# A change to a kernel

A Trainium2 kernel in Tile for eight cores. Each change is traced through the code before it is run; then its result is given, and at the end why.

## The reference

~~~python
import numpy as np
import jax
import jax.numpy as jnp
def _softmax(x, axis=-1):
    return jax.nn.softmax(x, axis=axis)
def _gelu(x):
    return jax.nn.gelu(x, approximate=True)
def _silu(x):
    return jax.nn.silu(x)
def _sigmoid(x):
    return jax.nn.sigmoid(x)
def _layernorm(x, axis=-1, eps=1e-05):
    m = jnp.mean(x, axis=axis, keepdims=True)
    v = jnp.var(x, axis=axis, keepdims=True)
    return (x - m) / jnp.sqrt(v + eps)
def _scatter_add(tgt, idx, src, axis=0):
    return tgt.at[idx].add(src)
def _segment_sum(src, seg, n):
    return jax.ops.segment_sum(src, seg, n)
kernel_name = 'mk_xattn_ffn_d1_seqx_r2_4f4bd9'
def setup_float32(seed: int=0):
    np.random.seed(seed)
    _w = jnp.asarray
    def _rec_inputs():
        import jax
        import jax.numpy as jnp
        _rk = jax.random.key(0)
        x = -0.000125 + 0.9999 * jax.random.normal(jax.random.fold_in(_rk, 1), (8, 512, 2048), jnp.float32)
        _lenS = 512 - jax.random.randint(jax.random.fold_in(_rk, 7), (8,), 0, max(1, 512 // 4) + 1, jnp.int32)
        _lenS2 = 512 - jax.random.randint(jax.random.fold_in(_rk, 8), (8,), 0, max(1, 512 // 4) + 1, jnp.int32)
        _ctx_4096P = jax.random.normal(jax.random.fold_in(_rk, 11), (8, 16, 2048), jnp.float32)
        _ctx_4096c = jax.random.dirichlet(jax.random.fold_in(_rk, 511), 0.3 * jnp.ones((16,), jnp.float32), (8, 512))
        _ctx_4096t = jnp.einsum('bsk,bkd->bsd', _ctx_4096c, _ctx_4096P)
        _ctx_4096t = _ctx_4096t * jax.lax.rsqrt(jnp.mean(jnp.square(_ctx_4096t)) + 1e-12) * 0.953939
        ctx_4096 = -1.52775e-05 + 0.999936 * (_ctx_4096t + 0.3 * jax.random.normal(jax.random.fold_in(_rk, 611), (8, 512, 2048), jnp.float32))
        return (x, ctx_4096)
    x, ctx_4096 = _rec_inputs()
    def _L0_xattn_setup():
        import jax, jax.numpy as jnp
        import numpy as np
        H = 8
        C = 2
        def _autocorrelation(Q, K, V):
            B, L, D = Q.shape
            d = D // H
            q = Q.reshape(B, L, H, d).transpose(0, 2, 1, 3)
            k = K.reshape(B, L, H, d).transpose(0, 2, 1, 3)
            v = V.reshape(B, L, H, d).transpose(0, 2, 1, 3)
            qf = jnp.fft.fft(q, axis=2)
            kf = jnp.fft.fft(k, axis=2)
            corr = jnp.fft.ifft(qf * jnp.conj(kf), axis=2).real
            topk = int(C * np.log(L))
            w, idx = jax.lax.top_k(corr.transpose(0, 1, 3, 2), topk)
            w = jax.nn.softmax(w, axis=-1)
            pos = jnp.arange(L)[:, None]
            out = jnp.zeros_like(v)
            for i in range(topk):
                g = jnp.minimum(idx[:, :, None, :, i] + pos, L - 1)
                out = out + w[:, :, None, :, i] * jnp.take_along_axis(v, g, axis=2)
            return out.transpose(0, 2, 1, 3).reshape(B, L, D)
        key = jax.random.key(0)
        k1, k2, k3 = jax.random.split(key, 3)
        B, L, D = (16, 256, 2048)
        Q = jax.random.normal(k1, (B, L, D), dtype=jnp.float32)
        K = jax.random.normal(k2, (B, L, D), dtype=jnp.float32)
        V = jax.random.normal(k3, (B, L, D), dtype=jnp.float32)
        return {'Q': Q, 'K': K, 'V': V}
    _L0_xattn_all = _L0_xattn_setup()
    _L0_xattn_in = {k: v for k, v in _L0_xattn_all.items() if k in ()}
    del _L0_xattn_all
    def _L0_ffn_setup():
        import jax, jax.numpy as jnp
        import numpy as np
        IN_F = 2048
        OUT_F = 2048
        RANK = 8
        NUM_EXPERTS = 64
        TOP_K = 16
        ROUTER_DIM = 16
        ALPHA = 32
        SCALING = ALPHA / TOP_K
        BOTTLENECK = NUM_EXPERTS * RANK
        key = jax.random.key(0)
        ks = jax.random.split(key, 5)
        x = jax.random.normal(ks[0], (4, 2048, IN_F), dtype=jnp.float32)
        bound_a = float(np.sqrt(6.0 / IN_F))
        A_w = jax.random.uniform(ks[1], (BOTTLENECK, IN_F), jnp.float32, -bound_a, bound_a)
        B_w = jax.random.normal(ks[2], (OUT_F, BOTTLENECK), dtype=jnp.float32) * 0.02
        Wq_w = jax.random.normal(ks[3], (ROUTER_DIM, IN_F), dtype=jnp.float32) * 0.02
        keys = jax.random.normal(ks[4], (NUM_EXPERTS, ROUTER_DIM), dtype=jnp.float32) * 0.01
        return {'x': x, 'A_w': A_w, 'B_w': B_w, 'Wq_w': Wq_w, 'keys': keys}
    _L0_ffn_all = _L0_ffn_setup()
    _L0_ffn_in = {k: v for k, v in _L0_ffn_all.items() if k in ('A_w', 'B_w', 'Wq_w', 'keys')}
    del _L0_ffn_all
    return {'x': x, 'ctx_4096': ctx_4096, 'L0_ffn_A_w': _L0_ffn_in['A_w'], 'L0_ffn_B_w': _L0_ffn_in['B_w'], 'L0_ffn_Wq_w': _L0_ffn_in['Wq_w'], 'L0_ffn_keys': _L0_ffn_in['keys']}
def reference_float32(x, ctx_4096, L0_ffn_A_w, L0_ffn_B_w, L0_ffn_Wq_w, L0_ffn_keys):
    import jax
    import jax.numpy as jnp
    def _L0_xattn_ref(Q, K, V):
        import jax, jax.numpy as jnp
        import numpy as np
        H = 8
        C = 2
        def _autocorrelation(Q, K, V):
            B, L, D = Q.shape
            d = D // H
            q = Q.reshape(B, L, H, d).transpose(0, 2, 1, 3)
            k = K.reshape(B, L, H, d).transpose(0, 2, 1, 3)
            v = V.reshape(B, L, H, d).transpose(0, 2, 1, 3)
            qf = jnp.fft.fft(q, axis=2)
            kf = jnp.fft.fft(k, axis=2)
            corr = jnp.fft.ifft(qf * jnp.conj(kf), axis=2).real
            topk = int(C * np.log(L))
            w, idx = jax.lax.top_k(corr.transpose(0, 1, 3, 2), topk)
            w = jax.nn.softmax(w, axis=-1)
            pos = jnp.arange(L)[:, None]
            out = jnp.zeros_like(v)
            for i in range(topk):
                g = jnp.minimum(idx[:, :, None, :, i] + pos, L - 1)
                out = out + w[:, :, None, :, i] * jnp.take_along_axis(v, g, axis=2)
            return out.transpose(0, 2, 1, 3).reshape(B, L, D)
        return _autocorrelation(Q, K, V)
    def _L0_ffn_ref(x, A_w, B_w, Wq_w, keys):
        import jax, jax.numpy as jnp
        import numpy as np
        IN_F = 2048
        OUT_F = 2048
        RANK = 8
        NUM_EXPERTS = 64
        TOP_K = 16
        ROUTER_DIM = 16
        ALPHA = 32
        SCALING = ALPHA / TOP_K
        BOTTLENECK = NUM_EXPERTS * RANK
        q = jnp.einsum('bsd,rd->bsr', x, Wq_w)
        scores = jnp.einsum('bsr,er->bse', q, keys)
        top_vals, top_idx = jax.lax.top_k(scores, TOP_K)
        top_w = jax.nn.softmax(top_vals, axis=-1)
        gate = jnp.sum(jax.nn.one_hot(top_idx, NUM_EXPERTS, dtype=top_w.dtype) * top_w[..., None], axis=-2)
        z = jnp.einsum('bsd,nd->bsn', x, A_w)
        z = z.reshape(*z.shape[:-1], NUM_EXPERTS, RANK)
        z_gated = (z * gate[..., None]).reshape(*z.shape[:-2], BOTTLENECK)
        out = jnp.einsum('bsn,on->bso', z_gated, B_w) * SCALING
        return out
    x = x + _L0_xattn_ref(_layernorm(x, axis=-1), ctx_4096, ctx_4096)
    x = x + _L0_ffn_ref(_layernorm(x, axis=-1), L0_ffn_A_w, L0_ffn_B_w, L0_ffn_Wq_w, L0_ffn_keys)
    return x
_drawn_inputs = setup_float32
def setup_float32(seed=0):
    import zlib
    import numpy as np
    out = dict(_drawn_inputs(seed))
    spreads = {}
    factors = {}
    for name, (base, spread) in spreads.items():
        noise = np.random.default_rng([zlib.crc32(name.encode()), seed]).standard_normal(out[name].shape)
        drawn = base * np.exp(spread * noise) if base else spread * noise
        out[name] = jnp.asarray(drawn.astype(out[name].dtype))
    for name, factor in factors.items():
        out[name] = (out[name] * factor).astype(out[name].dtype)
    return out
def setup_inputs():
    return {k: jnp.asarray(v).astype(jnp.bfloat16) for k, v in setup_float32(0).items()}
def reference(**inputs):
    out = reference_float32(**{k: v.astype(jnp.float32) for k, v in inputs.items()})
    return jax.tree.map(lambda v: v.astype(jnp.bfloat16), out)
~~~

## The kernel

This version passes the check below.

~~~python
import contextlib
import ml_dtypes
import numpy as np
import concourse.bass as bass
import concourse.tile as tile
from concourse import mybir
from concourse.replica_groups import get_dma_mask_from_physical
from concourse.libnrt import PhysicalAddress, logical_to_physical_core_id
F32 = mybir.dt.float32
I32 = mybir.dt.int32
F16 = mybir.dt.float16
BF16 = mybir.dt.bfloat16
ACT = mybir.ActivationFunctionType
ALU = mybir.AluOpType
AX = mybir.AxisListType
N = 512
D = 2048
CH = ((0, 256), (512, 512), (1024, 512), (1536, 512), (256, 256))
NCH = len(CH)
RSC = 64.0
def input_shard_spec():
    return {
        "x": (("core_a", "core_b", "hbm"), None, None),
        "ctx_4096": (("core_a", "core_b", "hbm"), None, None),
    }
def _mats():
    j = np.arange(256)
    f = np.arange(256)
    th0 = 2 * np.pi * f / N
    fs = f.astype(np.float64)
    fs[0] = 256
    ths = 2 * np.pi * fs / N
    th1 = 2 * np.pi * (f + 0.5) / N
    fwd = np.stack(
        [
            np.cos(np.outer(j + 0.5, th0)),
            np.sin(np.outer(j + 0.5, ths)),
            np.cos(np.outer(j + 0.5, th1)),
            np.sin(np.outer(j + 0.5, th1)),
        ]
    )
    cn = -2 * fwd[2].sum(0)
    c0 = np.zeros(256)
    c0[0] = 512
    tau = np.concatenate([np.arange(255, -1, -1), np.arange(256, N)]) - 1.0
    ir = 2 * np.cos(np.outer(th0, tau))
    ir[0] = 1
    ii = -2 * np.sin(np.outer(ths, tau))
    ii[0] = -np.cos(np.pi * tau)
    ic = np.concatenate([ir, ii]) * 1024 / N
    u = 256.0 - np.arange(256)
    w = 32 / (2 * N)
    a1 = 2 * np.cos(np.outer(th0, u))
    a1[0] = 1
    a2 = -2 * np.sin(np.outer(th1, u))
    b1 = -2 * np.sin(np.outer(ths, u))
    b1[0] = 0
    b2 = 2 * np.cos(np.outer(th1, u))
    b1[:, 0] = 0
    b2[:, 0] = 0
    ny = np.cos(np.pi * u)
    fwd = fwd.reshape(4, 2, 128, 256).transpose(2, 0, 1, 3)
    ic = ic.reshape(4, 128, N).transpose(1, 0, 2)
    inv = np.stack([np.concatenate([a1, a2]), np.concatenate([b1, b2])]) * w
    inv = inv.reshape(2, 4, 128, 256).transpose(2, 0, 1, 3)
    rows = np.concatenate([c0, cn, ny * w])[None]
    eye = np.eye(128)
    sq = np.stack([eye, -eye], axis=1)
    sqb = np.stack([eye, eye[::-1]], axis=1)
    h = np.float16
    return (
        np.ascontiguousarray(fwd).astype(h),
        np.ascontiguousarray(ic).astype(h),
        np.ascontiguousarray(inv).astype(h),
        rows.astype(h),
        np.ascontiguousarray(sq).astype(h),
        np.ascontiguousarray(sqb).astype(ml_dtypes.bfloat16),
    )
def kernel(tc, ins, outs):
    nc = tc.nc
    x, ctx = ins["x"], ins["ctx_4096"]
    Aw, Bw, Wq, keys = (ins["L0_ffn_" + k] for k in ("A_w", "B_w", "Wq_w", "keys"))
    out = outs[0]
    V, S, T, G, Y_ = nc.vector, nc.scalar, nc.tensor, nc.gpsimd, nc.sync
    pid = Y_.partition_id()
    h_fwd, h_ic, h_inv, h_rows, h_sq, h_sqb = [nc.inline_tensor(m, name=f"cmat{i}") for i, m in enumerate(_mats())]
    with tc.sbuf_pool(name="cst", bufs=1) as cst:
        rows = cst.tile([1, 768], F16, name="rows")
        sq = cst.tile([128, 2, 128], F16, name="sq")
        sqb = cst.tile([128, 2, 128], BF16, name="sqb")
        x1 = cst.tile([128, 4, D], BF16, name="x1")
        RT = cst.tile([128, 16, 65], F16, name="RT")
        keysn = cst.tile([64, 16], BF16, name="keysn")
        keysT = cst.tile([16, 64], F16, name="keysT")
        st1 = cst.tile([128, 4, 4, 6], F32, name="st1")
        xT = cst.tile([128, 4, 16, 129], BF16, name="xT")
        avg = cst.tile([128, 128], F16, name="avg")
        am = cst.tile([128, 64], F16, name="am")
        mv1 = cst.tile([128, 4, 2], F32, name="mv1")
        mh = cst.tile([128, 4], F32, name="mh")
        rs1 = cst.tile([128, 4], F32, name="rs1")
        nb1 = cst.tile([128, 4], F32, name="nb1")
        Ib, Jb = sqb[:, 0], sqb[:, 1]
        phf = tc.sbuf_pool(name="phf", bufs=1, side="right")
        pf = phf.__enter__()
        ph1 = tc.sbuf_pool(name="ph1", bufs=1)
        p1 = ph1.__enter__()
        fwd = p1.tile([128, 4, 2, 256], F16, name="fwd")
        ic = p1.tile([128, 4, N], F16, name="ic")
        inv = p1.tile([128, 2, 4, 256], F16, name="inv")
        v511 = p1.tile([1, D], BF16, name="v511")
        cxt = []
        ci = cst.tile([128, 8], I32, name="ci")
        ci2 = cst.tile([128, 16], I32, name="ci2")
        xi = cst.tile([128, 2], I32, name="xi")
        G.iota(xi[:], pattern=[[-128, 2]], base=255, channel_multiplier=-1)
        G.iota(ci2[:], pattern=[[-1024, 2], [1, 8]], base=2032, channel_multiplier=-8)
        G.iota(ci[:], pattern=[[-512, 2], [1, 4]], base=1016, channel_multiplier=-4)
        def gather(dst, src, idx):
            G.indirect_dma_start(out=dst, out_offset=None, in_=src, in_offset=bass.IndirectOffsetOnAxis(ap=idx, axis=0))
        def load_ctx(c):
            c0, w = CH[c]
            t = pf.tile([128, 4, w], BF16, name="cx", bufs=2)
            src = ctx[0].rearrange("t (c w) -> (t c) w", w=w)
            idx, per = (ci, 4) if w == 512 else (ci2, 8)
            for a in range(2):
                n = 128 - a
                j = a * per + c0 // w
                gather(t[0:n, a], src, idx[0:n, j : j + 1])
            Y_.dma_start(out=t[127:128, 1], in_=ctx[0, 511:512, c0 : c0 + w])
            Y_.dma_start(out=t[:, 2:4], in_=ctx[0, 255:511, c0 : c0 + w].rearrange("(a p) c -> p a c", p=128))
            return t
        xmq = pf.tile([128, 2, D], BF16, name="xmq")
        Y_.dma_start(out=xmq[:, 0], in_=x[0, 256:384, :])
        Y_.dma_start(out=xmq[:, 1], in_=x[0, 384:512, :])
        gather(x1[:, 0], x[0], xi[:, 0:1])
        cxt.append(load_ctx(0))
        gather(x1[:, 1], x[0], xi[:, 1:2])
        Y_.dma_start(out=rows[:], in_=h_rows[:, :])
        Y_.dma_start(out=v511[:], in_=ctx[0, 511:512, :])
        Y_.dma_start(out=keysn[:], in_=keys[:, :])
        Y_.dma_start(out=sq[:], in_=h_sq[:, :, :])
        for o in range(2):
            Y_.dma_start(out=fwd[:, 2 * o : 2 * o + 2], in_=h_fwd[:, 2 * o : 2 * o + 2])
        cxt.append(load_ctx(1))
        Y_.dma_start(out=ic[:], in_=h_ic[:, :, :])
        Y_.dma_start(out=inv[:], in_=h_inv[:, :, :, :])
        Y_.dma_start(out=x1[0:1, 2], in_=x[0, 511:512, :])
        Y_.dma_start(out=x1[1:128, 2], in_=x[0, 256:383, :])
        Y_.dma_start(out=x1[:, 3], in_=x[0, 383:511, :])
        Y_.dma_start(out=sqb[:], in_=h_sqb[:, :, :])
        wqn = xT[0:16, 3]
        Y_.dma_start(out=wqn[:, :, 0:128], in_=Wq[:, :].rearrange("r (a b) -> r a b", b=128))
        G.memset(mh[:], -0.5)
        G.memset(avg[:], 1.0 / 64)
        G.memset(xT[:, 0, :, 128:129], 1.0)
        G.memset(RT[:, :, 64:65], 1.0)
        pp = tc.psum_pool(name="pp", bufs=1, reuse_waits="tile")
        ps = pp.__enter__()
        def dft(dst, tag, ring, part, src, cs, scale, corr=None):
            m = 2 * ring + part
            def step(f):
                p = ps.tile([128, cs.stop - cs.start], F32, name=tag, bufs=2)
                fs = slice(f * 128, (f + 1) * 128)
                last = corr is None or (ring == 0 and f == 1)
                for k in range(2):
                    T.matmul(p[:], fwd[:, m, k, fs], src[:, k], start=(k == 0), stop=(k == 1 and last))
                if not last:
                    T.matmul(p[:], rows[0:1, 256 * ring + f * 128 : 256 * ring + (f + 1) * 128], v511[0:1, cs], start=False, stop=True)
                S.activation(dst[:, f], p[:], ACT.Copy, scale=scale)
            return [lambda: step(0), lambda: step(1)]
        def half(eng, tag, dst, a, b, c, d, add):
            t = (pf if tag == "ptmp" else p1).tile([128, 2, dst.shape[-1]], F16, name=tag, bufs=2)
            eng.tensor_mul(dst, a, b)
            eng.tensor_mul(t[:], c, d)
            (eng.tensor_add if add else eng.tensor_sub)(dst, dst, t[:])
        def xq(s):
            return x1[:, s] if s < 2 else xmq[:, s - 2]
        kk, Ps, cko = {}, {}, {}
        def keo(c):
            w, t = CH[c][1], cxt[c]
            ke = pf.tile([128, 2, w], F16, name="ke", bufs=2)
            ko = pf.tile([128, 2, w], F16, name="ko", bufs=2)
            E = V if c == 1 else G
            E.tensor_add(ke[:], t[:, 2:4], t[:, 0:2])
            E.tensor_sub(ko[:], t[:, 2:4], t[:, 0:2])
            cko[c] = ke, ko
        def kdft(c):
            c0, w = CH[c]
            cs = slice(c0, c0 + w)
            ke, ko = cko[c]
            kh = p1.tile([128, 9, w], F16, name="kh", bufs=3)
            Cp, Ck, Sk, Cn, Sn = kh[:, 0:3:2], kh[:, 1:3], kh[:, 3:5], kh[:, 5:7], kh[:, 7:9]
            kk[c] = Ck, Sk, Cp, Cn, Sn
            def fix():
                G.tensor_copy(kh[:, 0], kh[:, 1])
                G.tensor_copy(kh[0:1, 0], kh[0:1, 3])
                G.memset(kh[0:1, 3], 0.0)
            cc = dft(Ck, "mf", 0, 0, ke, cs, 1 / 32, corr=True)
            ss = dft(Sk, "mf", 0, 1, ko, cs, 1 / 32)
            s0 = ss[0]
            ss[0] = lambda: (s0(), fix())
            return cc + ss + dft(Cn, "mf", 1, 0, ke, cs, 1 / 32, corr=True) + dft(Sn, "mf", 1, 1, ko, cs, 1 / 32)
        def qpre(c):
            c0, w = CH[c]
            cs = slice(c0, c0 + w)
            qn = pf.tile([128, 4, w], F16, name="qn", bufs=1)
            for s in range(4):
                if c > 1 and s > 1:
                    S.activation(qn[:, s], xq(s)[:, cs], ACT.Identity, bias=nb1[:, s : s + 1], scale=rs1[:, s : s + 1])
                else:
                    V.tensor_scalar(qn[:, s], xq(s)[:, cs], rs1[:, s : s + 1], nb1[:, s : s + 1], ALU.mult, ALU.add)
            qe = pf.tile([128, 2, w], F16, name="qe", bufs=2)
            qo = pf.tile([128, 2, w], F16, name="qo", bufs=2)
            V.tensor_add(qe[:], qn[:, 2:4], qn[:, 0:2])
            ei = (V if c < 2 else G).tensor_sub(qo[:], qn[:, 2:4], qn[:, 0:2])
            qh = pf.tile([128, 2, 2, w], F16, name="qh", bufs=2)
            cko[c] = qe, qo, qh
            return ei
        def qdft(c):
            c0, w = CH[c]
            cs = slice(c0, c0 + w)
            qe, qo, qh = cko[c]
            return dft(qh[:, 0], "mf", 0, 0, qe, cs, 1 / 32) + dft(qh[:, 1], "mf", 0, 1, qo, cs, 1 / 32)
        def qprod(c):
            Ck, Sk, Cp, Cn, Sn = kk[c]
            qh = cko[c][2]
            P = p1.tile([128, 2, 2, CH[c][1]], F16, name="P", bufs=2)
            Ps[c] = P
            return [
                lambda: half(V, "ptmp", P[:, 0], qh[:, 0], Ck, qh[:, 1], Sk, True),
                lambda: half(V, "ptmp", P[:, 1], qh[:, 0], Sk, qh[:, 1], Cp, False),
            ]
        wts, tst = {}, {}
        def corr(c, i):
            cp = ps.tile([128, N], F32, name="cp", bufs=3)
            tst[c, i] = cp
            for k in range(4):
                T.matmul(cp[:], Ps[c][:, k // 2, k % 2, i * 128 : i * 128 + 128], ic[:, k], start=(k == 0), stop=(k == 3))
        def top(c, i):
            cp = tst[c, i]
            m16 = p1.tile([128, 16], F32, name="m16", bufs=3)
            scr = p1.tile([128, N], F32, name="scr", bufs=2)
            nb = p1.tile([128, 2], F32, name="sm", bufs=3)
            ew = p1.tile([128, N], F16, name="ew", bufs=3)
            V.max(m16[:, 0:8], cp[:])
            V.tensor_scalar(nb[:, 0:1], m16[:, 0:1], -1.0, None, ALU.mult)
            V.match_replace(scr[:], m16[:, 0:8], cp[:], -3.0e38)
            S.activation(ew[:], cp[:], ACT.Exp, bias=nb[:, 0:1])
            V.max(m16[:, 8:16], scr[:])
            tst[c, i] = cp, ew, m16, nb[:, 1:2]
        def maskw(c, i):
            cp, ew, m16, lz = tst[c, i]
            sg = p1.tile([128, N], F16, name="sg", bufs=3)
            dg = p1.tile([128, 2, 128], F16, name="dg", bufs=3)
            V.scalar_tensor_tensor(sg[:], cp[:], m16[:, 11:12], ew[:], ALU.is_ge, ALU.mult, accum_out=lz)
            V.reciprocal(lz, lz)
            S.activation(dg[:], sq[:], ACT.Copy, scale=lz)
            tst[c, i] = sg, dg
        def flip(c, i):
            sg, dg = tst[c, i]
            if i == 0:
                wts[c] = p1.tile([128, 4, CH[c][1]], F16, name="wt", bufs=2)
            wp = ps.tile([128, 4, 128], F32, name="wp", bufs=1)
            for o in range(2):
                for a in range(2):
                    M = sg[:, 256 + a * 128 : 384 + a * 128]
                    F = sg[:, a * 128 : a * 128 + 128]
                    T.matmul(wp[:, 2 * o + a], M, dg[:, 0], start=True, stop=False)
                    T.matmul(wp[:, 2 * o + a], F, dg[:, o], start=False, stop=True)
            S.activation(wts[c][:, :, i * 128 : i * 128 + 128], wp[:], ACT.Copy)
        bk = {}
        def wdft(c):
            c0, w = CH[c]
            cs = slice(c0, c0 + w)
            wt = wts[c]
            wh = p1.tile([128, 4, 2, w], F16, name="wh", bufs=2)
            bk[c] = wh
            r = []
            t2 = "mf" if c == NCH - 1 else "mb"
            for ring in (1, 0):
                r += dft(wh[:, 2 * ring], "mb", ring, 0, wt[:, 0:2], cs, 1.0)
                r += dft(wh[:, 2 * ring + 1], t2, ring, 1, wt[:, 2:4], cs, 1.0)
            return r
        def yprod(c):
            w = CH[c][1]
            Ck, Sk, Cp, Cn, Sn = kk[c]
            wh = bk[c]
            Y = p1.tile([128, 4, 2, w], F16, name="Y", bufs=2)
            bk[c] = Y
            zt = p1.tile([128, 2, w], F16, name="gtmp", bufs=2)
            return [
                lambda: G.tensor_mul(Y[:, 1], Cn, wh[:, 3]),
                lambda: half(V, "ytmp", Y[:, 3], Cn, wh[:, 2], Sn, wh[:, 3], True),
                lambda: G.tensor_mul(zt[:], Sn, wh[:, 2]),
                lambda: half(V, "ytmp", Y[:, 2], Cp, wh[:, 1], Sk, wh[:, 0], False),
                lambda: G.tensor_sub(Y[:, 1], Y[:, 1], zt[:]),
                lambda: half(V, "ytmp", Y[:, 0], Ck, wh[:, 0], Sk, wh[:, 1], True),
            ]
        def inverse(c):
            c0, w = CH[c]
            Y = bk[c]
            tab = p1.tile([128, 2, 2, w], F16, name="tab", bufs=2)
            bk[c] = tab
            def step(ab, i):
                isl = slice(i * 128, (i + 1) * 128)
                pa = ps.tile([128, w], F32, name="mb", bufs=2)
                if ab == 0:
                    T.matmul(pa[:], rows[0:1, 512 + i * 128 : 640 + i * 128], Y[0:1, 2, 0], start=True, stop=False)
                for k in range(4):
                    T.matmul(pa[:], inv[:, ab, k, isl], Y[:, 2 * ab + k // 2, k % 2], start=(k == 0 and ab == 1), stop=(k == 3))
                S.activation(tab[:, ab, i], pa[:], ACT.Copy)
            return [lambda ab=ab, i=i: step(ab, i) for ab in (1, 0) for i in range(2)]
        def finish(c):
            c0, w = CH[c]
            cs = slice(c0, c0 + w)
            tab = bk[c]
            ts = p1.tile([128, 2, w], F16, name="ts", bufs=1)
            if c == NCH - 1:
                with tc.high_priority():
                    V.tensor_add(ts[:, 0], tab[:, 0, 0], tab[:, 1, 0])
                    V.tensor_add(x1[:, 0, cs], x1[:, 0, cs], ts[:, 0])
                    turn(c, ((0,),))
                V.tensor_add(ts[:, 1], tab[:, 0, 1], tab[:, 1, 1])
            else:
                V.tensor_add(ts[:], tab[:, 0], tab[:, 1])
            V.tensor_sub(tab[:, 0], tab[:, 0], tab[:, 1])
            (V if c >= NCH - 2 else G).tensor_copy(tab[0:1, 0, 0], v511[0:1, cs])
            a = 1 if c == NCH - 1 else 0
            V.tensor_add(x1[:, a:2, cs], x1[:, a:2, cs], ts[:, a:2])
            rest = lambda: (G if c <= NCH - 2 else V).tensor_add(x1[:, 2:4, cs], x1[:, 2:4, cs], tab[:, 0])
            if c != NCH - 2:
                rest()
            return rest
        def turn(c, groups=((0, 1), (2, 3)), pool=None, tag="mf"):
            c0, w = CH[c]
            nk = w // 128
            for rr in groups:
                nr = len(rr)
                tp = (pool or ps).tile([128, nr, nk, 128], BF16, name=tag, bufs=2)
                for i, r in enumerate(rr):
                    for k in range(nk):
                        ch = c0 + k * 128
                        T.transpose(tp[:, i, k], x1[:, r, ch : ch + 128], Jb if r < 2 else Ib)
                S.copy(xT[:, rr[0] : rr[0] + nr, c0 // 128 : c0 // 128 + nk, 0:128], tp[:])
        late = [CH[-1][0] // 128 + i for i in range(CH[-1][1] // 128)]
        KO = [k for k in range(16) if k not in late] + late
        hd = {}
        def scores(r, ks):
            sp = hd[r][0]
            for k in ks:
                xk = xT[:, r, k, 0:128]
                if r != 2:
                    T.matmul(sp[:, 128:256], xk, xk, start=(k == KO[0]), stop=False)
                T.matmul(sp[:, 0:65], xk, RT[:, k], start=(r == 2 and k == KO[0]), stop=(k == KO[-1]))
        def zt(r, n):
            zp = hd[r][1]
            if r == 2:
                return hd[r][1 + n // 2][:, n % 2]
            return zp[:, n] if r > 0 or n < 3 else hd[r][2]
        def zs(r, ks, ns=range(4)):
            nt = 128 if r > 0 else 129
            whole = ks == KO or r == 2
            for n in ns:
                for k in ks:
                    T.matmul(
                        zt(r, n),
                        AT[:, k, n * 128 : (n + 1) * 128],
                        xT[:, r, k, 0:nt],
                        start=((whole or n in (0, 3)) and k == KO[0]),
                        stop=((whole or n >= 2) and k == KO[-1]),
                    )
        def centre():
            p = ps.tile([128, 64], F32, name="mf", bufs=2)
            for k in range(16):
                T.matmul(p[:], avg[:], RT[:, k, 0:64], start=(k == 0), stop=(k == 15))
            S.activation(am[:], p[:], ACT.Copy, scale=64.0 / D)
            G.tensor_sub(RT[:, :, 0:64], RT[:, :, 0:64], am[:].unsqueeze(1).to_broadcast([128, 16, 64]))
        with tc.high_priority():
            sq1 = cst.tile([128, 4], F32, name="sq1")
            def sums(src, mean, square):
                n = src.shape[-1]
                for f, scale, acc in ((ACT.Copy, 1.0 / n, mean), (ACT.Square, n**-0.5, square)):
                    jk = pf.tile([128, 4, 512], F16, name="qn", bufs=1)
                    jk = jk[:].rearrange("p a b -> p (a b)")[:, 0:n]
                    S.activation(jk, src, f, scale=scale, accum_out=acc)
            sums(xq(3), mv1[:, 3, 0:1], sq1[:, 3:4])
            sums(xq(1)[:, 1536:2048], sq1[:, 0:1], sq1[:, 1:2])
            G.memset(st1[:, 1, 3, 0:4:3], 256.0)
            for s, n in ((2, 4), (0, 4), (1, 3)):
                for g in range(n):
                    V.bn_stats(st1[:, s, g], xq(s)[:, g * 512 : (g + 1) * 512])
                if s == 1:
                    V.tensor_copy(st1[:, 1, 3, 1:6:3], sq1[:, 0:1].to_broadcast([128, 2]))
                    V.scalar_tensor_tensor(sq1[:, 1:2], sq1[:, 0:1], sq1[:, 0:1], sq1[:, 1:2], ALU.mult, ALU.subtract)
                    V.tensor_scalar(st1[:, 1, 3, 2:6:3], sq1[:, 1:2].to_broadcast([128, 2]), -256.0, None, ALU.mult)
                V.bn_aggr(mv1[:, s], st1[:, s])
            V.scalar_tensor_tensor(sq1[:, 2:3], mv1[:, 3, 0:1], mv1[:, 3, 0:1], sq1[:, 3:4], ALU.mult, ALU.subtract)
            V.tensor_scalar(mv1[:, 3, 1:2], sq1[:, 2:3], -1.0, None, ALU.mult)
            V.tensor_scalar(rs1[:], mv1[:, :, 1], 1e-5, None, ALU.add)
            powi = G.tensor_tensor(rs1[:], rs1[:], mh[:], op=ALU.pow)
            nbi = V.scalar_tensor_tensor(nb1[:], mv1[:, :, 0], -1.0, rs1[:], ALU.mult, ALU.mult)
        def run(steps):
            for f in steps:
                f()
        def span(steps, i, n):
            return steps[len(steps) * i // n : len(steps) * (i + 1) // n]
        def router_weights():
            kp = ps.tile([16, 64], BF16, name="mb", bufs=2)
            T.transpose(kp[:], keysn[:], Ib[0:64, 0:64])
            V.tensor_copy(keysT[:], kp[:])
            for g in range(2):
                rp = ps.tile([128, 8, 64], F32, name="mb", bufs=2)
                for k in range(8):
                    T.matmul(rp[:, k], wqn[:, g * 8 + k, 0:128], keysT[:], start=True, stop=True)
                S.activation(RT[:, g * 8 : g * 8 + 8, 0:64], rp[:], ACT.Copy, scale=RSC)
        def load_weights():
            phf.__exit__(None, None, None)
            phw = tc.sbuf_pool(name="phw", bufs=1, side="right", reuse_waits="tile")
            pw = phw.__enter__()
            AT = pw.tile([128, 16, N], BF16, name="AT")
            BT = pw.tile([128, 4, D], BF16, name="BT")
            Y_.dma_start_transpose(out=AT[:], in_=Aw[:, :])
            Y_.dma_start_transpose(out=BT[:], in_=Bw[:, :])
            return phw, AT, BT
        if True:
            keo(0)
            with tc.issue_after(powi.ins):
                run(kdft(0))
            qi = qpre(0)
            run(qdft(0))
            run(qprod(0))
            warm = ps.tile([128, 2, 128], F32, name="wp", bufs=1)
            for _ in range(70):
                T.matmul(warm[:], avg[:], avg[:].unsqueeze(1).to_broadcast([128, 2, 128]), start=True, stop=True)
            with tc.issue_after(qi.ins):
                keo(1)
            for c in range(NCH - 1):
                nt = CH[c][1] // 128
                nxt, prv = c + 1 < NCH, c > 0
                if c == 0:
                    corr(c, 0)
                ks = kdft(c + 1) if nxt else []
                ws = wdft(c - 1) if prv else []
                ys, qs, iv, qp = [], [], [], []
                for i in range(nt):
                    if i + 1 < nt:
                        corr(c, i + 1)
                    top(c, i)
                    if i == 0:
                        run(ws)
                        run(ks[:2])
                    if i == nt // 2 - 1:
                        run(ks[2:])
                        if prv:
                            ys = yprod(c - 1)
                            run(ys[:2])
                        if nxt:
                            qi = qpre(c + 1)
                            qs = qdft(c + 1)
                    if i == nt // 2:
                        run(qs)
                        run(ys[2:4])
                    if i > 0:
                        flip(c, i - 1)
                    if i == nt - 1:
                        run(ys[4:])
                        if nxt:
                            qp = qprod(c + 1)
                            run(qp[:1])
                        if prv:
                            iv = inverse(c - 1)
                            run(iv[:2])
                    maskw(c, i)
                run(qp[1:])
                run(iv[2:])
                flip(c, nt - 1)
                if nxt:
                    corr(c + 1, 0)
                if prv:
                    finish(c - 1)
                    turn(c - 1)
                if c == 0:
                    router_weights()
                if c + 2 < NCH:
                    with tc.issue_after((qi if c > 0 else powi).ins):
                        cxt.append(load_ctx(c + 2))
                        keo(c + 2)
                if c + 2 == NCH:
                    phw, AT, BT = load_weights()
            c = NCH - 1
            corr(c, 1)
            top(c, 0)
            ws = wdft(c - 1)
            run(ws[:4])
            top(c, 1)
            run(ws[4:])
            maskw(c, 0)
            maskw(c, 1)
            flip(c, 0)
            flip(c, 1)
            ys = yprod(c - 1)
            run(ys)
            iv = inverse(c - 1)
            ws = wdft(c)
            run(ws[:1] + iv[:1] + ws[1:4] + iv[1:2] + ws[4:])
            run(iv[2:])
            run(yprod(c))
            centre()
            rest = finish(c - 1)
            turn(c - 1, ((0,),))
            run(inverse(c))
            hd[0] = (
                ps.tile([128, 256], F32, name="cp", bufs=3),
                ps.tile([128, 3, 129], F32, name="cp", bufs=3),
                ps.tile([128, 129], F32, name="cp", bufs=3),
            )
            scores(0, KO[:14])
            zs(0, KO[:10])
            rest()
            finish(c)
            scores(0, KO[14:])
            hd[2] = [ps.tile([128, 256], F32, name="mb", bufs=2), ps.tile([128, 2, 128], F32, name="mb", bufs=2)]
        ph1.__exit__(None, None, None)
        with tc.sbuf_pool(name="ph2", bufs=1, reuse_waits="tile") as p2:
            quarters = [(0, 512), (512, 1024), (1024, 1536), (1536, 2048)]
            order = (0, 2, 1, 3)
            pieces = {r: quarters for r in order}
            pieces[0] = [(0, 256), (256, 512)] + quarters[1:]
            land = {(r, lo): p2.tile([128, 7, hi - lo], BF16, name=f"land{r}_{lo}") for r in order for lo, hi in pieces[r]}
            lands = [t[:] for t in land.values()]
            os = [p2.tile([128, D], BF16, name=f"o{r}") for r in range(4)]
            mv2 = p2.tile([128, 4, 5], F32, name="mv2")
            asum = p2.tile([128, 4], F32, name="asum")
            gates_of = {}
            queue, held = [], []
            def gates(r):
                sp = hd[r][0]
                sc = p2.tile([128, 3, 64], F32, name="scs", bufs=2)
                m8 = p2.tile([128, 20], F32, name="m8", bufs=2)
                jk = p2.tile([128, 128], F32, name="jk", bufs=1)
                sqs, nm, rr, r2, mu = (mv2[:, r, i : i + 1] for i in range(5))
                if r != 2:
                    V.tensor_tensor_reduce(jk[:], sp[:, 128:256], Ib, RSC * RSC / D, RSC * RSC * 1e-5, ALU.mult, ALU.add, sqs)
                else:
                    V.reduce_sum(sqs, pr[:], axis=AX.X)
                    V.tensor_scalar(sqs, sqs, RSC * RSC * 1e-5, None, ALU.add)
                V.tensor_scalar(nm, sp[:, 64:65], -RSC * RSC / D / D, None, ALU.mult)
                V.scalar_tensor_tensor(rr, sp[:, 64:65], nm, sqs, ALU.mult, ALU.add)
                G.tensor_tensor(rr, rr, mh[:, 0:1], op=ALU.pow)
                V.tensor_scalar(mu, sp[:, 64:65], -64.0 / D, None, ALU.mult)
                dmu = p2.tile([128, 128], F16, name="dmu", bufs=1)
                V.tensor_scalar(dmu[:], sq[:, 0], mu, None, ALU.mult)
                mp = ps.tile([128, 512], F32, name="wp", bufs=1)[:, 0:128]
                T.matmul(mp, avg[:], dmu[:], start=True, stop=True)
                V.max(m8[:, 0:8], sp[:, 0:64])
                V.tensor_scalar(sc[:, 0], sp[:, 0:64], m8[:, 0:1], None, ALU.subtract)
                V.match_replace(sc[:, 1], m8[:, 0:8], sp[:, 0:64], -3.0e38)
                m2i = V.max(m8[:, 8:16], sc[:, 1])
                ex = S.activation(sc[:, 2], sc[:, 0], ACT.Exp, scale=rr)
                mub = p2.tile([128, 128], F32, name="mub", bufs=2)
                with tc.issue_after(ex.ins):
                    S.copy(mub[:], mp)
                with tc.issue_after(m2i.ins):
                    V.tensor_scalar(r2, rr, 2.0 * RSC, None, ALU.mult)
                V.scalar_tensor_tensor(sc[:, 1], sp[:, 0:64], m8[:, 15:16], sc[:, 2], ALU.is_ge, ALU.mult, accum_out=m8[:, 17:18])
                V.reciprocal(m8[:, 18:19], m8[:, 17:18])
                ge = p2.tile([128, 64, 8], BF16, name="ge", bufs=2)
                gi = V.tensor_scalar(ge[:], sc[:, 1].unsqueeze(2).to_broadcast([128, 64, 8]), m8[:, 18:19], r2, ALU.mult, ALU.mult)
                gp = ps.tile([128, 512], F32, name="wp", bufs=1)[:].rearrange("p (n t) -> p n t", n=4)
                gef = ge[:].rearrange("p e r -> p (e r)")
                for n in range(4):
                    T.matmul(gp[:, n], gef[:, n * 128 : (n + 1) * 128], Ib, start=True, stop=True)
                gates_of[r] = mub, gp, gi.ins
            def ffn(r, between):
                mub, gp, gi = gates_of[r]
                zf = p2.tile([128, 4, 128], F32, name="zf", bufs=1)
                zg = p2.tile([128, 4, 128], BF16, name="zg", bufs=2)
                cut = 2 if r > 0 else 4
                for m in range(0, 4, cut):
                    for n in range(m, m + cut):
                        z = zt(r, n)
                        a = z[:, 128:129] if r == 0 else asum[:, n : n + 1]
                        with tc.issue_after(gi) if n > 0 else contextlib.nullcontext():
                            V.scalar_tensor_tensor(zf[:, n], mub[:], a, z[:, 0:128], ALU.mult, ALU.add)
                    for n in range(m, m + cut, 2):
                        zi = V.tensor_mul(zg[:, n : n + 2], zf[:, n : n + 2], gp[:, n : n + 2])
                if r == 0:
                    with tc.issue_after(zi.ins):
                        V.tensor_copy(asum[:, 0:3], hd[0][1][:, :, 128])
                        V.tensor_copy(asum[:, 3:4], hd[0][2][:, 128:129])
                o = os[r]
                for q in range(4):
                    cuts = [c for c in pieces[r] if c[0] // 512 == q]
                    for lo, hi in cuts:
                        early = q == 1 or (r == 0 and lo == 0)
                        po = ps.tile([128, hi - lo], F32, name="cp" if early else "mf", bufs=3 if early else 2)[:]
                        with tc.issue_after(pi.ins) if (r == 0 and 0 < lo <= 1024) or (r == 2 and lo == 512) else contextlib.nullcontext():
                            for n in range(4):
                                pi = T.matmul(po, zg[:, n], BT[:, n, lo:hi], start=(n == 0), stop=(n == 3 and r >= 2))
                        if r < 2:
                            pi = T.matmul(po, Jb, x1[:, r, lo:hi], start=False, stop=True)
                            S.copy(o[:, lo:hi], po)
                        else:
                            V.tensor_add(o[:, lo:hi], po, x1[:, r, lo:hi])
                        send(o[:, lo:hi], land[r, lo])
                        queue.append((o[:, lo:hi].unsqueeze(1), slice(0, 1), r, slice(lo, hi)))
                        held.append((land[r, lo][:], slice(1, 8), r, slice(lo, hi)))
                        if r > 0 or q >= 1:
                            n = 1 if r > 0 or q == 1 else 4
                            if r == 0 and q == 1:
                                queue[:0] = held[:1]
                            else:
                                queue.extend(held[:n])
                            del held[:n]
                        for st in queue:
                            store(*st)
                        queue.clear()
                    if q == 0:
                        q0i = pi
                    if q == 0 and r == 0:
                        with tc.issue_after(pi.ins):
                            scores(2, KO[10:])
                    if q == (2 if r == 2 else 1):
                        between(q0i.ins)
                    if q == 2 and r == 0:
                        hd[2].append(ps.tile([128, 2, 128], F32, name="cp", bufs=3))
                    if q == 2 and r == 0:
                        with tc.issue_after(q0i.ins):
                            zs(2, KO[14:], (0,))
                            zs(2, KO, (1,))
                    if q == 3 and r == 0:
                        zs(2, KO, (2, 3))
                for st in held:
                    store(*st)
                held.clear()
            def store(src, ranks, r, cols):
                if r < 2:
                    parts = [(0, 128, 128 - 128 * r)]
                elif r == 3:
                    parts = [(0, 128, 383)]
                else:
                    parts = [(0, 1, 511), (1, 112, 256), (113, 15, 368)]
                for p0, n, t0 in parts:
                    Y_.dma_start(
                        out=out[ranks, t0 : t0 + n, cols].rearrange("b t c -> t b c"),
                        in_=src[p0 : p0 + n],
                        cond=(pid == 0),
                    )
            sent = [0]
            def send(src, dst):
                sem = cc.sems[sent[0]]
                for arm in tc.SwitchCoreId([mybir.EngineType.Pool], n=256):
                    rank = arm.logical % 8
                    l0 = arm.logical - rank
                    pas = [
                        PhysicalAddress.from_phys(logical_to_physical_core_id(l0 + k, arm.node_id_4), node_id=arm.node_id_4)
                        for k in range(8)
                    ]
                    pa = pas[0]
                    masks = [get_dma_mask_from_physical(p.phys, pa.phys) for p in pas]
                    if rank == 0:
                        if sent[0] == 0:
                            cc.wait_entry_barrier(synchronizes=lands)
                        cc.wait_inc(sem, sum(m.bit_count() for m in masks[1:]), acquire=[dst[:]])
                    else:
                        cc.remote_dma(
                            dst[:, rank - 1],
                            src,
                            remote_sem=sem,
                            pid=pa.pnc,
                            routing_id=pa.rid,
                            local_sem=cc.sems[len(lands)],
                            dma_engine_mask=masks[rank],
                        )
                        if sent[0] == len(lands) - 1:
                            cc.wait_inc(cc.sems[len(lands)], masks[rank].bit_count() * len(lands), acquire_for_writing=[t[:] for t in os])
                sent[0] += 1
            with tc.collective(replica_groups=[list(range(8))], shared_outs=lands, sems=len(lands) + 1) as cc:
                gates(0)
                zs(0, KO[10:])
                j2 = os[3][:, 0:512]
                pr = cst.tile([128, 4], F32, name="pr")
                for i in range(4):
                    S.activation(j2, x1[:, 2, i * 512 : (i + 1) * 512], ACT.Square, scale=RSC / D**0.5, accum_out=pr[:, i : i + 1])
                turn(NCH - 2, ((2, 3), (1,)))
                turn(NCH - 1, ((2,), (1,), (3,)))
                scores(2, KO[:10])
                zs(2, KO[:14], (0,))
                for r, nx in zip(order, order[1:] + (None,)):
                    if nx is None:
                        ffn(r, lambda q0i: None)
                        break
                    if nx != 2:
                        tag, n = ("cp", 3) if nx == 1 else ("mb", 2)
                        hd[nx] = (ps.tile([128, 256], F32, name=tag, bufs=n), ps.tile([128, 4, 128], F32, name=tag, bufs=n))
                    def between(q0i):
                        if nx != 2:
                            with tc.issue_after(q0i):
                                scores(nx, KO)
                        gates(nx)
                    ffn(r, between)
                    if r > 0:
                        zs(nx, KO)
        pp.__exit__(None, None, None)
        phw.__exit__(None, None, None)
~~~

## The check

Each version is built for the chip and then run in the instruction-level simulator with its race detector on. The run must end, and the outputs must be finite and agree with the reference within bounds. A version can fail by a data race, a semaphore race, a deadlock, NaN or inf, wrong values, a read of memory that it has not written, or a refusal by the build. The simulator fills memory that was never written with NaN and refuses most reads of bytes that still belong to an earlier tile. Tile gives a tile its slot at its first write; tiles of one tag take their slots in the order in which the code first writes them, while other ready work may be reordered; a deadlock over slots is found when the kernel is built.

## Change 1, to the kernel above

~~~diff
--- before.py
+++ after.py
@@ -593,12 +593,13 @@
                 for q in range(4):
                     cuts = [c for c in pieces[r] if c[0] // 512 == q]
                     for lo, hi in cuts:
+                        by_add = r >= 2 or (r == 0 and q >= 2)
                         early = q == 1 or (r == 0 and lo == 0)
                         po = ps.tile([128, hi - lo], F32, name="cp" if early else "mf", bufs=3 if early else 2)[:]
                         with tc.issue_after(pi.ins) if (r == 0 and 0 < lo <= 1024) or (r == 2 and lo == 512) else contextlib.nullcontext():
                             for n in range(4):
-                                pi = T.matmul(po, zg[:, n], BT[:, n, lo:hi], start=(n == 0), stop=(n == 3 and r >= 2))
-                        if r < 2:
+                                pi = T.matmul(po, zg[:, n], BT[:, n, lo:hi], start=(n == 0), stop=(n == 3 and by_add))
+                        if not by_add:
                             pi = T.matmul(po, Jb, x1[:, r, lo:hi], start=False, stop=True)
                             S.copy(o[:, lo:hi], po)
                         else:
~~~

### Trace

1. The diff, in order.
   - It adds `by_add = r >= 2 or (r == 0 and q >= 2)`, a Python flag.
   - The `stop` of the last weight matmul into `po` now follows `by_add` instead of `r >= 2`.
   - The branch now tests `not by_add`. For r = 0, q = 2 and q = 3 (columns 1024:1536 and 1536:2048) the residual matmul `T.matmul(po, Jb, x1[:, r, lo:hi], ...)` and `S.copy(o[:, lo:hi], po)` give way to `V.tensor_add(o[:, lo:hi], po, x1[:, r, lo:hi])`. Buffers: `po` of tag `mf` (bufs 2), `x1[:, 0]`, `os[0]`. No semaphore, pool or shape changes.

2. Values of the flag by trip.
   - r = 0: pieces (0,256), (256,512) and (512,1024) have q = 0, 0, 1, so `by_add` is False. Pieces (1024,1536) and (1536,2048) have q = 2, 3, so it is True.
   - r = 2 and r = 3: True, as before. r = 1: False, as before.
   - Exactly two pieces change.

3. Does the accumulation group close? For the changed pieces n = 0 carries start and n = 3 carries stop, with no later matmul into `po`. For the unchanged r < 2 pieces n = 3 has stop False and the `Jb` matmul has `stop=True`. Each group has one start and one stop. This closes.

4. Is the new operand set legal? `po` is [128, 512] fp32, 2 KiB, one bank. The add has one PSUM input, one SBUF bf16 input and a bf16 SBUF output. The Trainium skill's PSUM page allows VectorE at most one tensor input from PSUM, and this has one. The narrow-write rule concerns PSUM outputs only, and `o` is in SBUF. Legal.

5. Does `pi` still name what the orderings need? At q = 2 `pi` is now the n = 3 matmul. The piece lo = 1024 still sits in `tc.issue_after(pi.ins)` with `pi` from lo = 512, where the `Jb` matmul is still issued. lo = 1536 has no such edge. `q0i` is set at q = 0 from an unchanged piece. Closes.

6. Can the move from ScalarE to VectorE deadlock on slots? The two `mf` pieces are freed by VectorE adds that depend only on their own matmuls and `x1`.
   - Between q = 1 and q = 2, `gates(2)` puts VectorE work ahead, which waits on `hd[2][0]` from `scores(2, KO[10:])` (written before it) and on `wp`, whose earlier tile is read by the `tensor_mul` calls at the top of `ffn(0)`.
   - None of that waits for an `mf` piece of q = 2 or 3. No cycle shows.

7. Is `os[0]` ordered against its send? `send(o[:, lo:hi], land[r, lo])` still follows the write in code; Tile tracks the VectorE write as it did ScalarE's. The column ranges are disjoint, and the count of sends is unchanged. Closes.

8. Are the bytes of `x1[:, 0]` the right ones, row by row? The index is `G.iota(xi[:], pattern=[[-128, 2]], base=255, channel_multiplier=-1)`, so `xi[p, 0]` = 255 - p. `gather(x1[:, 0], x[0], xi[:, 0:1])` places token 255 - p in partition p: partition 0 holds 255, partition 64 holds 191, partition 127 holds 128. `finish` adds the attention part in place and keeps that order.

9. Which token does partition p of `po` hold? `turn` transposes r < 2 with `Jb`, where `Jb` is `eye[::-1]`. Column j of `xT[:, 0]` is therefore partition 127 - j of `x1[:, 0]`, token 255 - (127 - j) = 128 + j. `zg` keeps that column order, so row p of `po` is token 128 + p. `store` agrees: for r = 0 it writes `(0, 128, 128)`, partition p to token 128 + p.

10. So does the direct add match rows? The removed `matmul(po, Jb, x1[...])` computes `Jb.T @ x1`, which moves partition 127 - p to row p. The new add takes partition p itself, token 255 - p, for output token 128 + p. Row 0 (token 128) receives the residual of token 255; row 127 (token 255) that of token 128. Equality needs p = 127 - p, which no integer satisfies, so all 128 rows are wrong. For r = 2 and 3 `turn` uses `Ib`, so their direct add is sound.

11. Size of the error: the residual `x` has unit scale and its rows are independent. Tokens 128 to 255, columns 1024 to 2047, in every batch element carry another token's residual. The values stay finite and written.

12. Weighing: legality, stop flags, slots and sends all close. The one fault is the lost row reversal, met on every schedule and large against any plausible bound. The forecast is a run that ends with finite, wrong output.

Verdict before the run: it gives wrong values (chance of passing: 2 in 100).

### Result

The version gave wrong values.

~~~text
AssertionError: relative error 4.289508e-01 > 2e-2
assert 0.42895075396326393 < 0.02
~~~

## Why change 1 failed

Another version passed the same check. Against the failing version:

~~~diff
--- before.py
+++ after.py
@@ -593,17 +593,26 @@
                 for q in range(4):
                     cuts = [c for c in pieces[r] if c[0] // 512 == q]
                     for lo, hi in cuts:
-                        by_add = r >= 2 or (r == 0 and q >= 2)
                         early = q == 1 or (r == 0 and lo == 0)
                         po = ps.tile([128, hi - lo], F32, name="cp" if early else "mf", bufs=3 if early else 2)[:]
-                        with tc.issue_after(pi.ins) if (r == 0 and 0 < lo <= 1024) or (r == 2 and lo == 512) else contextlib.nullcontext():
-                            for n in range(4):
-                                pi = T.matmul(po, zg[:, n], BT[:, n, lo:hi], start=(n == 0), stop=(n == 3 and by_add))
-                        if not by_add:
-                            pi = T.matmul(po, Jb, x1[:, r, lo:hi], start=False, stop=True)
-                            S.copy(o[:, lo:hi], po)
+                        if r == 0 and q == 3:
+                            for h in (lo, lo + 256):
+                                ph = po[:, h - lo : h - lo + 256]
+                                for n in range(4):
+                                    T.matmul(ph, zg[:, n], BT[:, n, h : h + 256], start=(n == 0), stop=False)
+                                T.matmul(ph, Jb, x1[:, r, h : h + 256], start=False, stop=True)
+                                S.copy(o[:, h : h + 256], ph)
+                                if h == lo:
+                                    zs(2, KO, range(2, 4))
                         else:
-                            V.tensor_add(o[:, lo:hi], po, x1[:, r, lo:hi])
+                            with tc.issue_after(pi.ins) if (r == 0 and 0 < lo <= 1024) or (r == 2 and lo == 512) else contextlib.nullcontext():
+                                for n in range(4):
+                                    pi = T.matmul(po, zg[:, n], BT[:, n, lo:hi], start=(n == 0), stop=(n == 3 and r >= 2))
+                            if r < 2:
+                                pi = T.matmul(po, Jb, x1[:, r, lo:hi], start=False, stop=True)
+                                S.copy(o[:, lo:hi], po)
+                            else:
+                                V.tensor_add(o[:, lo:hi], po, x1[:, r, lo:hi])
                         send(o[:, lo:hi], land[r, lo])
                         queue.append((o[:, lo:hi].unsqueeze(1), slice(0, 1), r, slice(lo, hi)))
                         held.append((land[r, lo][:], slice(1, 8), r, slice(lo, hi)))
@@ -630,8 +639,6 @@
                         with tc.issue_after(q0i.ins):
                             zs(2, KO[14:], (0,))
                             zs(2, KO, (1,))
-                    if q == 3 and r == 0:
-                        zs(2, KO, (2, 3))
                 for st in held:
                     store(*st)
                 held.clear()
~~~

The diff sends two r = 0 pieces, columns 1024:1536 and 1536:2048, through `V.tensor_add(o[:, lo:hi], po, x1[:, r, lo:hi])`. `x1[:, 0]` is gathered by `base=255, channel_multiplier=-1`, so partition p holds token 255 - p. `turn` transposes r < 2 with `Jb`, so row p of `po` is token 128 + p, and `store` writes it there. The removed `T.matmul(po, Jb, x1[:, r, lo:hi], ...)` reversed the partitions of the residual; a VectorE add keeps them. Token 128 + p therefore receives the residual of token 255 - p, in all 128 rows.

That is 128 x 1024 of 512 x 2048 outputs per batch element, one eighth. If two residual rows are independent and alike in size, the error is about sqrt(2/8) = 0.5 of the residual's norm. So 0.429 is plausible; this is an estimate, as the metric is not printed.

Hunk 1 removes `by_add`: q = 2 takes the `r < 2` branch with `Jb` again, and q = 3 accumulates `T.matmul(ph, Jb, x1[:, r, h : h + 256], ...)` in two halves. That cures it. The deciding rule comes from the code, with the Trainium skill's TensorE page giving a matmul as `lhsT.T @ rhs`. A chip would store the same misplaced rows (not run).

The trace in hindsight. Step 10 decided it, resting on steps 8 and 9: 255 - p in `x1[:, 0]` against 128 + p in `po`, equal for no integer p. Step 2's two changed pieces and step 11's tokens 128 to 255 with columns 1024 to 2047 recount correctly. One clause of step 6 is inexact: no VectorE instruction in `gates(2)` touches `wp`, which TensorE writes there and `S.copy(mub[:], mp)` reads; its conclusion that no cycle shows does not rest on that. The result settles the wrong values; the build and the run reached the comparison, so the stop-flag, legality and slot questions of steps 3, 4 and 6 did not stop this version. No second fault was named.

To carry over. When a residual added by a matmul with a permutation matrix is moved to an elementwise add, write down which token each partition holds in both operands; the add is sound only for blocks whose order is not reversed.
